# A change to a kernel

A Trainium2 kernel in raw Bass. Each change is traced through the code before it is run; then its result is given, and at the end why.

## The inputs

From the reference program:

~~~python
kernel_name = 'mk_adj_resnorm_d4_adj_r2_b09a2d'
~~~

The reference program's inputs, by name, type and shape:

~~~text
x: float32 [1354, 128]
adj: float32 [1354, 1354]
L0_gnn_Wq: float32 [1024, 128]
L0_gnn_Wk: float32 [1024, 128]
L0_gnn_Wv: float32 [1024, 128]
L0_gnn_Wo: float32 [128, 1024]
L1_gnn_W: float32 [128, 128]
L1_gnn_b: float32 [128]
L2_gnn_kernel: float32 [128, 128]
L2_gnn_bias: float32 [128]
L3_gnn_v_node_feats: float32 [4096, 128]
L3_gnn_uv_W1: float32 [128, 128]
L3_gnn_uv_b1: float32 [128]
L3_gnn_uv_W2: float32 [128, 128]
L3_gnn_uv_b2: float32 [128]
L3_gnn_uv_W3: float32 [128, 128]
L3_gnn_uv_b3: float32 [128]
L3_gnn_vu_W1: float32 [128, 128]
L3_gnn_vu_b1: float32 [128]
L3_gnn_vu_W2: float32 [128, 128]
L3_gnn_vu_b2: float32 [128]
L3_gnn_vu_W3: float32 [128, 128]
L3_gnn_vu_b3: float32 [128]
~~~

## The kernel

This version passes the check below. Parts that the changes do not touch are left out, as marked.

~~~python
from contextlib import ExitStack
import concourse.bass as bass
from concourse import mybir
F32 = mybir.dt.float32
BF16 = mybir.dt.bfloat16
ALU = mybir.AluOpType
ACT = mybir.ActivationFunctionType
AX = mybir.AxisListType
N = 1354
D = 128
H = 8
P = 128
T = -(-N // P)
NPAD = T * P
KROWS = -(-N // T)
NKEYS = [KROWS if t < N - T * (KROWS - 1) else KROWS - 1 for t in range(T)]
RP = [min(P, N - P * i) for i in range(T)]
G = N * D
SCALE = float(D) ** -0.5
EPS = 1e-5
HG = 4
NG = D // HG
CW = [452, 452, 450]
C0 = [0, 452, 904]
MW = 452
M0 = [0, 451, 902]
NC = len(CW)
STEPS = NC * T
PAIRS = HG * T * NC // 2
BATCHES = [(0, 4), (4, 4), (8, T - 8)]
SLOTS = PAIRS + len(BATCHES)
PARTS = 3
SROWS = PARTS * PARTS * H
ZROWS = 96
MAXROWS = ZROWS + PARTS
ALLROWS = MAXROWS + PARTS
V1 = H + 1
RING = 6
LAG = 4
ACT_LEAD = RING
DVE_LEAD = RING
AHEAD = 17
ADD, MUL, PE = "a", "m", "p"
KIND = "mammamammammammamammammammamammam"
assert len(KIND) == STEPS
A_PAIRS, P_PAIRS = 0, 4
STEP_PAIRS = {ADD: A_PAIRS, PE: P_PAIRS}
# ... lines 48 to 50 left out
PAIRS_IN = []
# ... lines 52 to 54 left out
PASS_PAIRS = [PAIRS_IN[(w - AHEAD) % STEPS] for w in range(STEPS)]
PAIR_FROM = [sum(PASS_PAIRS[:w]) for w in range(STEPS + 1)]
BATCH_END = [next(w for w in range(STEPS) if 2 * PAIR_FROM[w] >= (i + n) * HG * NC) for i, n in BATCHES[:-1]] + [STEPS]
ADDS = KIND.count(ADD)
EXPS = STEPS - ADDS
MULS = KIND.count(MUL)
A_PLANS = ["0123V", "01P23V", "0P12P3V"]
M_PLANS = ["0123V", "0P123V", "P01P23V", "P01P2P3V", "P0P1P2P3V"]
P_PLANS = ["0123V", "01P23V", "0P12P3V", "0P1P2P3V", "0P1P2P3PV"]
PLANS = {ADD: A_PLANS, MUL: M_PLANS, PE: P_PLANS}
def slot_of(z):
    g, w = divmod(z, STEPS)
    return 0 if z == 0 else SLOTS * g + PAIR_FROM[w] + sum(w > e for e in [0] + BATCH_END[:-1]) - 1
def batch_before(z):
    g, w = divmod(z, STEPS)
    if z and w == 0:
        return len(BATCHES) * g - 1
    return len(BATCHES) * g + BATCH_END.index(w) if w in BATCH_END else None
def plan(u, maxing):
    p = 9
    items = []
    for x in PLANS[kind(u)][PAIRS_IN[u % STEPS]]:
        if x != "P":
            items.append(x)
        elif maxing:
            p += 1
            items.append(p)
    return items
def adds_before(u):
    return u // STEPS * ADDS + KIND[: u % STEPS].count(ADD)
def muls_before(u):
    return u // STEPS * MULS + KIND[: u % STEPS].count(MUL)
def exps_before(u):
    return u // STEPS * (STEPS - ADDS) + (u % STEPS - KIND[: u % STEPS].count(ADD))
def slot(u):
    return u % (2 * STEPS) % RING
def last_user(u):
    return next(v for v in range(u - 1, u - 2 * RING - 1, -1) if slot(v) == slot(u))
def kind(u):
    return KIND[u % STEPS]
UV, VU = (2, 3, 4), (5, 6, 7)
PROPS = [("x", (0,), "silu"), ("out", (0,), "silu"), ("x", (1,), "relu"),
         ("x", UV, "leaky"), ("out", VU, "leaky"), ("out", UV, "leaky"), ("out", VU, "leaky"), ("out", UV, "leaky")]
NORM_AFTER = {1: 1, 2: 2, 7: 3}
def wave(layers):
    return [(st, c - st) for c in range(NC + layers) for st in range(layers + 1) if 0 <= c - st < NC]
def build(nc, x, adj, wqkv, wo, weights, biases, out):
    ctx = ExitStack()
    with ctx:
        def sem(name):
            return ctx.enter_context(nc.semaphore(name))
        def sb(name, shape, dt):
            return ctx.enter_context(nc.sbuf_tensor(name, shape, dt))
        qk_parts = nc.dram_tensor("qk_parts", [2, PARTS, H, G], BF16, kind="Internal").ap()
        v_rows = nc.dram_tensor("v_rows", [G * V1], F32, kind="Internal").ap()
        x_cols = nc.dram_tensor("x_cols", [D, N], F32, kind="Internal").ap()
        max_rows = [nc.dram_tensor(f"max_rows{b}", [PARTS, HG * n, P], BF16, kind="Internal").ap()
                    for b, (_, n) in enumerate(BATCHES)]
        att = nc.dram_tensor("att", [V1, G], F32, kind="Internal").ap()
        adjT = sb("adjT", [P, T, N], F32)
        ident = sb("ident", [P, P], F32)
        ident2 = sb("ident2", [P, P], F32)
        v_sb = sb("v_sb", [P, 2, HG, T * V1], F32)
        o_sb = sb("o_sb", [P, 2, 452], F32)
        maxes = sb("maxes", [P, 2 * PAIRS], F32)
        negmax = sb("negmax", [P, P], F32)
        rowrem = sb("rowrem", [16, P], F32)
        rowparts = sb("rowparts", [16, len(BATCHES), PARTS, P], BF16)
        biasrow = sb("biasrow", [PARTS, NPAD], BF16)
        ones3 = sb("ones3", [PARTS, KROWS], BF16)
        epst = sb("epst", [P, 1], F32)
        avg = sb("avg", [P, P], F32)
        EBSZ = MULS * 452
        QSZ, KSZ = 2 * HG * NPAD // 2, 2 * HG * N // 2
        RSZ = RING * HG * 452
        arena = sb("arena", [P, EBSZ + QSZ + KSZ + RSZ], F32)
        EB0, Q0, K0, R0 = 0, EBSZ, EBSZ + QSZ, EBSZ + QSZ + KSZ
        def carve(at, shape, rows=P, dt=F32):
            size = 1
            for n in shape:
                size *= n
            words = size if dt == F32 else size // 2
            v = arena[0:rows, at:at + words]
            if dt != F32:
                v = v.bitcast(dt)
            if len(shape) == 1:
                return v
            names = "abcd"[: len(shape)]
            return v.rearrange(f"p ({' '.join(names)}) -> p {' '.join(names)}",
                               **{k: n for k, n in zip(names, shape)})
        ebias = carve(EB0, [MULS, 452])
        q_sb = carve(Q0, [2, HG, NPAD], P, BF16)
        k_sb = carve(K0, [2, HG, N], P, BF16)
        ring = carve(R0, [RING, HG, 452])
        x_nat = carve(EB0, [T, D])
        wT = carve(EB0 + T * D, [3, 1024])
        rem = [carve(EB0 + T * D + 3072 + 1024 * i, [1024]) for i in range(2)]
        assert T * D + 3072 + 2048 <= EBSZ
        w_nat = carve(R0, [3, H, D])
        parts = [carve(R0 + 3072 + 1536 * i, [PARTS, 1024], P, BF16) for i in range(2)]
        v_out = [carve(R0 + 6144, [P, V1]), carve(EB0 + T * D + 5120, [P, V1])]
        xT0 = carve(R0 + 6144 + P * V1, [NPAD])
        adj_nat = [carve(R0 + NPAD * i, [NPAD]) for i in range(2)]
        assert 6144 + P * V1 + NPAD <= RSZ and T * D + 5120 + P * V1 <= EBSZ and 2 * NPAD <= 3072
        at = 0
        oT = carve(0, [H, N]); at += H * N
        o_nat = [carve(at + V1 * P * i, [V1, P]) for i in range(3)]; at += 3 * V1 * P
# ... lines 162 to 175 left out
        ps = ctx.enter_context(nc.psum_tensor("ps", [P, 8, 512], F32))
        ST_BANK, PV_BANK = 4, 7
        s_ident = sem("s_ident")
        w_loaded = [sem(f"w_loaded{i}") for i in range(3)]
        x_loaded = sem("x_loaded")
        small_loaded = sem("small_loaded")
        fill = sem("fill")
        wt_ready = sem("wt_ready")
        wt_read = sem("wt_read")
        proj_ready = sem("proj_ready")
        proj_read = sem("proj_read")
        rem1_ready = sem("rem1_ready")
        part2_ready = sem("part2_ready")
        part3_ready = sem("part3_ready")
        parts_stored = [sem(f"parts_stored{i}") for i in range(2)]
        v_stored = [sem(f"v_stored{i}") for i in range(2)]
        adj_loaded = [sem(f"adj_loaded{i}") for i in range(2)]
        adjt_ready = sem("adjt_ready")
        adjt_read = sem("adjt_read")
        bmax_ready = sem("bmax_ready")
        brow_ready = sem("brow_ready")
        brow_step = sem("brow_step")
        brow_copied = sem("brow_copied")
        bb_ready = sem("bb_ready")
        eb_sum = sem("eb_sum")
        eb_ready = sem("eb_ready")
        pv_clear = sem("pv_clear")
# ... lines 203 to 216 left out
        o_copied = sem("o_copied")
# ... lines 218 to 246 left out
        N_ADJ = 3
        TB = [(0, 4), (4, 4), (8, T - 8)]
        @block.sync
        def _(sp):
# ... lines 251 to 255 left out
            def load_adj(i):
                if i == 0:
                    sp.wait_ge(wt_ready, 9)
                    sp.wait_ge(wt_read, 9)
                    sp.dma_start(x_cols, xT0[:, 0:N]).then_inc(xt_stored, 16)
                if i >= 2:
                    sp.wait_ge(adjt_ready, N_ADJ * (i - 1))
                    sp.wait_ge(bmax_ready, i - 1)
                sp.dma_start(adj_nat[i % 2][0:RP[i], 0:N], adj[P * i:P * i + RP[i], :]).then_inc(adj_loaded[i % 2], 16)
            for i in range(2):
                load_adj(i)
            for i in range(T):
                r = RP[i]
                for w in range(2):
                    e = 2 * i + w
                    sp.wait_ge(part3_ready, e + 1)
                    for k in range(PARTS):
                        sp.dma_start(qk_parts[w, k, :, P * P * i:P * P * i + r * P].rearrange("h (r j) -> r h j", j=P),
                                     parts[e % 2][0:r, k, :].rearrange("p (h j) -> p h j", h=H)).then_inc(parts_stored[e % 2], 16)
                sp.wait_ge(proj_read, 3 * i + 3)
                sp.dma_start(v_rows[P * P * V1 * i:P * V1 * (P * i + r)].rearrange("(r j) -> r j", j=P * V1),
                             v_out[i % 2][0:r, :, :].rearrange("p j h -> p (j h)")).then_inc(v_stored[i % 2], 16)
            for i in range(2):
                sp.wait_ge(parts_stored[i], 48 * T)
                sp.wait_ge(v_stored[i], 16 * len(range(i, T, 2)))
            def load_qk(g, par):
                for b in range(PARTS):
                    sp.dma_start(q_sb[24 * b:24 * b + 24, par, :, 0:N],
                                 qk_parts[0].rearrange("k h g -> (k h) g")[:, bass.ds(g * (HG * N), HG * N)]
                                 .rearrange("r (a n) -> r a n", a=HG)).then_inc(qk_loaded[par], 16)
                    for a in range(PARTS):
                        sp.dma_start(k_sb[24 * b + 8 * a:24 * b + 8 * a + 8, par, :, :].rearrange("r a n -> r (a n)"),
                                     qk_parts[1, b, :, bass.ds(g * (HG * N), HG * N)]).then_inc(qk_loaded[par], 16)
            def load_v(g, par):
                src = v_rows[bass.ds(g * (HG * N * V1), HG * N * V1)].rearrange("(a m) -> a m", a=HG)
                full = (KROWS - 1) * T * V1
                sp.dma_start(v_sb[0:KROWS - 1, par, :, :],
                             src[:, 0:full].rearrange("a (p x) -> p a x", x=T * V1)).then_inc(v_loaded[par], 16)
                sp.dma_start(v_sb[KROWS - 1:KROWS, par, :, 0:V1], src[:, full:full + V1].rearrange("(o a) x -> o a x", o=1)).then_inc(v_loaded[par], 16)
            def maxrows(it, beta):
                gbase, b = divmod(beta, len(BATCHES))
                i0, n = BATCHES[b]
                sp.wait_ge(split_step, it * (6 * len(BATCHES)) + (3 * beta + 3))
                sp.dma_start(max_rows[b].rearrange("k x j -> x k j"), rowparts[0:HG * n, b, :, :]).then_inc(maxrow_stored, 16)
                sp.wait_ge(maxrow_stored, it * (32 * len(BATCHES)) + 16 * (beta + 1))
                sp.dma_start(q_sb[ZROWS:MAXROWS, gbase % 2, :, P * i0:P * (i0 + n)],
                             max_rows[b].rearrange("k (a i) j -> k a (i j)", a=HG)).then_inc(maxrow_loaded[b], 16)
            def store(g, q, c, cnt):
                sp.wait_ge(o_copied, cnt + 1)
                for a in range(HG):
                    sp.dma_start(att[:, bass.ds(g * (HG * N) + (a * N + C0[c]), CW[c])],
                                 o_sb[32 * a:32 * a + V1, q % 2, 0:CW[c]]).then_inc(o_stored[q % 2], 16)
            sp.wait_ge(fill, 4)
            load_qk(0, 0)
            load_qk(1, 1)
            load_v(0, 0)
            load_v(1, 1)
            for i in range(2, T):
                load_adj(i)
            sp.wait_ge(brow_step, 4)
            for k in range(PARTS):
                sp.dma_start(biasrow[k:k + 1, :].rearrange("o (i j) -> o i j", j=P), rowparts[0:T, 0, k, :]).then_inc(brow_copied, 16)
                for par in range(2):
                    for a in range(HG):
                        sp.dma_start(q_sb[MAXROWS + k:MAXROWS + k + 1, par, a, :].rearrange("o (i j) -> o i j", j=P),
                                     rowparts[0:T, 0, k, :]).then_inc(brow_copied, 16)
            maxrows(0, 0)
            def group(it, par, more_qk, more_max):
                g = it * 2 + par
                for c in range(NC - 1):
                    maxrows(it, 3 * par + c + 1)
                    store(g, NC * par + c, c, it * (2 * NC) + (NC * par + c + 1))
                if more_max:
                    maxrows(it, 3 * par + 3)
                if more_qk:
                    sp.wait_ge(st_ready, it * (2 * HG * STEPS) + HG * STEPS * (par + 1))
                    load_qk(g + 2, par)
                store(g, NC * par + 2, 2, it * (2 * NC) + (NC * par + 3))
                if more_qk:
                    sp.wait_ge(pv_done, it * (2 * STEPS) + STEPS * (par + 1))
                    load_v(g + 2, par)
# ... lines 337 to 360 left out
        def _(pool):
            nc.gpsimd.memset(ident[:], 0.0).then_inc(s_ident, 1)
            pool.wait_ge(s_ident, 1)
            nc.gpsimd.affine_select(out=ident[:], in_=ident[:], compare_op=ALU.not_equal, fill=1.0, base=0,
                                    pattern=[[-1, P]], channel_multiplier=1).then_inc(s_ident, 1)
            for e in range(2 * T):
                r = RP[e // 2]
                pool.wait_ge(rem1_ready, e + 1)
                nc.gpsimd.tensor_copy(parts[e % 2][0:r, 1, :], rem[e % 2][0:r, :]).then_inc(part2_ready, 1)
            pool.wait_ge(eb_ready, MULS)
            def mults(it, u):
                c, t = divmod(u % STEPS, T)
                pool.wait_ge(exps_done, it * (2 * HG * EXPS) + HG * (exps_before(u) + 1))
                w = ring[0:NKEYS[t], slot(u), :, 0:CW[c]]
                e = ebias[0:NKEYS[t], muls_before(u % STEPS), 0:CW[c]].unsqueeze(1).to_broadcast([NKEYS[t], HG, CW[c]])
                nc.gpsimd.tensor_tensor(w, w, e, ALU.mult).then_inc(mults_done, 1)
# ... lines 377 to 381 left out
        def _(act):
            for b in range(9):
                act.wait_ge(wt_ready, b + 1)
                if b < 3:
                    a = 512 * b
                    w = min(512, N - a)
                    nc.scalar.activation(xT0[:, a:a + w], ps[:, b % 8, 0:w], ACT.Copy).then_inc(wt_read, 1)
                else:
                    dst = wT[:, (b - 3) // 2, 512 * ((b - 3) % 2):512 * ((b - 3) % 2) + 512]
                    nc.scalar.activation(dst, ps[:, b % 8, :], ACT.Copy).then_inc(wt_read, 1)
            for i in range(T):
                r = RP[i]
                for w in range(3):
                    s = 3 * i + w
                    src = ps[0:r, 2 * (s % 4):2 * (s % 4) + 2, :].rearrange("p b n -> p (b n)")
                    act.wait_ge(proj_ready, s + 1)
                    if w < 2:
                        e = 2 * i + w
                        sc = SCALE if w == 0 else 1.0
                        if e >= 2:
                            act.wait_ge(part3_ready, e - 1)
                            act.wait_ge(parts_stored[e % 2], 48 * (e // 2))
                        nc.scalar.activation(rem[e % 2][0:r, :], src, ACT.Copy, scale=sc)
                        nc.scalar.activation(parts[e % 2][0:r, 0, :], src, ACT.Copy, scale=sc).then_inc(proj_read, 1)
                    else:
                        if i == 0:
                            act.wait_ge(fill, 1)
                        if i >= 2:
                            act.wait_ge(v_stored[i % 2], 16 * (i // 2))
                        nc.scalar.activation(v_out[i % 2][0:r, :, 0:H].rearrange("p j h -> p h j"),
                                             src.rearrange("p (h j) -> p h j", h=H), ACT.Copy).then_inc(proj_read, 1)
            for i in range(T):
                for b, (t0, nt) in enumerate(TB):
                    n = N_ADJ * i + b
                    act.wait_ge(adjt_ready, n + 1)
                    nc.scalar.activation(adjT[0:KROWS, t0:t0 + nt, P * i:P * i + RP[i]],
                                         ps[0:KROWS, n % 6, :].rearrange("p (t n) -> p t n", n=P)[:, 0:nt, 0:RP[i]],
                                         ACT.Copy).then_inc(adjt_read, 1)
            for m in range(MULS):
                act.wait_ge(eb_sum, m + 1)
                s = [s for s in range(STEPS) if kind(s) == MUL][m]
                e = ebias[0:NKEYS[s % T], m, 0:CW[s // T]]
# ... lines 424 to 435 left out
            def sbexps(it, u):
                if kind(u) != ADD:
                    return
                c, t = divmod(u % STEPS, T)
                act.wait_ge(adds_done, it * (2 * HG * ADDS) + HG * (adds_before(u) + 1))
                w = ring[0:NKEYS[t], slot(u), :, 0:CW[c]]
                nc.scalar.activation(w, w, ACT.Exp).then_inc(sbexp_done, 1)
            def copy_sums(it, q):
                act.wait_ge(pv_done, it * (2 * STEPS) + T * (q + 1))
                act.wait_ge(o_stored[q % 2], it * (64 * NC) + (64 * (q // 2) + 16))
                nc.scalar.activation(o_sb[0:96 + V1, q % 2, 0:CW[q % NC]], ps[0:96 + V1, PV_BANK, 0:CW[q % NC]],
                                     ACT.Copy).then_inc(o_copied, 1)
# ... lines 448 to 451 left out
            def body(it, last):
                for xx in range(2 * STEPS):
                    u = xx + ACT_LEAD
                    if xx % T == T - 1:
                        copy_sums(it, xx // T)
                    if u < 2 * STEPS or not last:
                        exps(it, u)
                    if u - 1 < 2 * STEPS or not last:
                        sbexps(it, u - 1)
# ... lines 461 to 475 left out
                def std(c):
                    act.wait_ge(var_ready, NC * k + c + 1)
                    nc.scalar.activation(sq[:, C0[c]:C0[c] + CW[c]], ps[:, 7, 0:CW[c]], ACT.Sqrt, bias=epst[:]).then_inc(std_ready, 1)
# ... lines 479 to 485 left out
            def naturals(k, rows):
                for b, (t0, nt) in enumerate(TB):
                    n = NC * k + b
                    act.wait_ge(nat_ready, n + 1)
                    nc.scalar.activation(nat[0:KROWS, t0:t0 + nt, :],
                                         ps[0:KROWS, 5 + b, 0:nt * D].rearrange("p (t d) -> p t d", d=D),
                                         ACT.Copy).then_inc(nat_read, 1)
# ... lines 493 to 514 left out
        def _(dve):
            def third(e):
                r = RP[e // 2]
                dve.wait_ge(part2_ready, e + 1)
                nc.vector.tensor_tensor(parts[e % 2][0:r, 2, :], rem[e % 2][0:r, :], parts[e % 2][0:r, 1, :],
                                        ALU.subtract).then_inc(part3_ready, 1)
            nc.vector.memset(v_out[0][:, :, H:V1], 1.0)
            nc.vector.memset(v_out[1][:, :, H:V1], 1.0)
            nc.vector.memset(avg[:], 1.0 / D)
            nc.vector.memset(epst[:], EPS)
            nc.vector.memset(ones3[:], 1.0).then_inc(fill, 1)
            nc.vector.memset(q_sb[0:64, :, :, N:NPAD], 0.0)
            nc.vector.memset(q_sb[64:96, :, :, :], 0.0).then_inc(fill, 1)
            nc.vector.memset(k_sb[64:96, :, :, :], 0.0)
            nc.vector.memset(k_sb[96:128, :, :, :], 1.0).then_inc(fill, 1)
            nc.vector.memset(v_sb[:], 0.0).then_inc(fill, 1)
            for i in range(2):
                nc.vector.memset(o_sb[:, i, :], 0.0).then_inc(o_stored[i], 16)
            for b in range(len(BATCHES)):
                nc.vector.memset(rowparts[:, b, :, :], 0.0).then_inc(maxrow_loaded[b], 16)
            dve.wait_ge(wt_ready, 9)
            for i in range(2):
                nc.vector.memset(adj_nat[i][:, N:NPAD], 0.0).then_inc(fill, 1)
            dve.wait_ge(s_ident, 2)
            nc.vector.tensor_scalar(ident2[:], ident[:], 2.0, None, ALU.mult).then_inc(fill, 1)
            for e in range(2 * T):
                i, w = divmod(e, 2)
                r = RP[i]
                dve.wait_ge(proj_read, 3 * i + w + 1)
                nc.vector.tensor_tensor(rem[e % 2][0:r, :], rem[e % 2][0:r, :], parts[e % 2][0:r, 0, :],
                                        ALU.subtract).then_inc(rem1_ready, 1)
                if e:
                    third(e - 1)
            third(2 * T - 1)
            nc.vector.memset(negmax[:], 0.0).then_inc(pv_clear, 1)
            dve.wait_ge(pv_clear, 1)
            for i in range(T):
                dve.wait_ge(adj_loaded[i % 2], 16 * (i // 2 + 1))
                nc.vector.tensor_reduce(negmax[0:RP[i], i:i + 1], adj_nat[i % 2][0:RP[i], 0:N], op=ALU.max,
                                        axis=AX.X, negate=True).then_inc(bmax_ready, 1)
            dve.wait_ge(brow_ready, 1)
            nc.vector.tensor_scalar(rowparts[0:T, 0, 0, :], ps[0:T, 6, 0:P], 2.0, None, ALU.mult).then_inc(brow_step, 1)
            dve.wait_ge(brow_step, 1)
            nc.vector.scalar_tensor_tensor(out=rowrem[0:T, :], in0=ps[0:T, 6, 0:P], scalar=2.0, in1=rowparts[0:T, 0, 0, :],
                                           op0=ALU.mult, op1=ALU.subtract).then_inc(brow_step, 1)
            dve.wait_ge(brow_step, 2)
            nc.vector.tensor_copy(rowparts[0:T, 0, 1, :], rowrem[0:T, :]).then_inc(brow_step, 1)
            dve.wait_ge(brow_step, 3)
            nc.vector.tensor_tensor(rowparts[0:T, 0, 2, :], rowrem[0:T, :], rowparts[0:T, 0, 1, :], ALU.subtract).then_inc(brow_step, 1)
            dve.wait_ge(v_stored[1], 16 * len(range(1, T, 2)))
            dve.wait_ge(adjt_read, N_ADJ * T)
            for m, s in enumerate(s for s in range(STEPS) if kind(s) == MUL):
                c, t = divmod(s, T)
                dve.wait_ge(bb_ready, c + 1)
                nc.vector.scalar_tensor_tensor(out=ebias[0:NKEYS[t], m, 0:CW[c]], in0=adjT[0:NKEYS[t], t, C0[c]:C0[c] + CW[c]],
                                               scalar=2.0, in1=ps[0:NKEYS[t], c, 0:CW[c]], op0=ALU.mult,
                                               op1=ALU.add).then_inc(eb_sum, 1)
            nc.vector.memset(ps[:, PV_BANK, :], 0.0).then_inc(o_copied, 1)
            def max_pair(it, z, p):
                sl = slot_of(z) + p
                col = 2 * (PAIR_FROM[z % STEPS] + p)
                dve.wait_ge(s_ready, it * (2 * SLOTS) + (sl + 1))
                nc.vector.tensor_reduce(maxes[:, col:col + 2], ps[:, 2 * (sl % 2):2 * (sl % 2) + 2, 0:MW], op=ALU.max,
                                        axis=AX.X).then_inc(s_read, 1)
            def batch_max(it, z):
                beta = batch_before(z + 1)
                if beta is None:
                    return
                i0, n = BATCHES[beta % 3]
                dve.wait_ge(s_read, it * (2 * SLOTS) + (slot_of(z) + PASS_PAIRS[z % STEPS]))
                nc.vector.tensor_reduce(negmax[:, 0:HG * n].rearrange("p (a i) -> p i a", i=n),
                                        maxes[:, HG * NC * i0:HG * NC * (i0 + n)].rearrange("p (i a c) -> p i a c", a=HG, c=NC),
                                        op=ALU.max, axis=AX.X, negate=True).then_inc(negmax_ready, 1)
            def split_max(it, z, sl):
                beta = batch_before(z)
                gbase, b = divmod(beta, len(BATCHES))
                n = HG * BATCHES[b][1]
                src = ps[0:n, 2 * (sl % 2), 0:P]
                dve.wait_ge(s_ready, it * (2 * SLOTS) + (sl + 1))
                if isinstance(it, int) and it == 0 and beta == 0:
                    dve.wait_ge(brow_copied, 16 * PARTS * (1 + 2 * HG))
                dve.wait_ge(maxrow_loaded[b], it * 32 + (16 * gbase + 16))
                nc.vector.tensor_copy(rowparts[0:n, b, 0, :], src).then_inc(split_step, 1)
                dve.wait_ge(split_step, it * (6 * len(BATCHES)) + (3 * beta + 1))
                nc.vector.tensor_tensor(rowrem[0:n, :], src, rowparts[0:n, b, 0, :], ALU.subtract).then_inc(s_read, 1)
                dve.wait_ge(s_read, it * (2 * SLOTS) + (sl + 1))
                nc.vector.tensor_copy(rowparts[0:n, b, 1, :], rowrem[0:n, :]).then_inc(split_step, 1)
                dve.wait_ge(split_step, it * (6 * len(BATCHES)) + (3 * beta + 2))
                nc.vector.tensor_tensor(rowparts[0:n, b, 2, :], rowrem[0:n, :], rowparts[0:n, b, 1, :],
                                        ALU.subtract).then_inc(split_step, 1)
# ... lines 605 to 614 left out
            def step(it, u, maxing, scoring=True):
                z = u + AHEAD
                for x in plan(u, maxing) if scoring else [p + 10 for p in range(PASS_PAIRS[z % STEPS])]:
                    if not isinstance(x, str):
                        max_pair(it, z, x - 10)
                    elif x != "V" and kind(u) == ADD:
                        add_bias(it, u, int(x))
                if maxing:
                    batch_max(it, z)
                if batch_before(z) is not None and (maxing or z == 2 * STEPS):
                    split_max(it, z, slot_of(z) + (PASS_PAIRS[z % STEPS] if maxing else 0))
            for u in range(-AHEAD, 0):
                step(0, u, True, False)
            for u in range(DVE_LEAD):
                step(0, u, True)
            with dve.Fori(0, NG // 2 - 1) as it:
                for xx in range(2 * STEPS):
# ... lines 632 to 645 left out
                def close(c):
                    cs = slice(C0[c], C0[c] + CW[c])
                    dve.wait_ge(std_ready, NC * k + c + 1)
                    nc.vector.reciprocal(sq[:, cs], sq[:, cs]).then_inc(inv_ready, 1)
                    dve.wait_ge(inv_ready, NC * k + c + 1)
                    nc.vector.tensor_tensor(xT[:, cs], cen[:, cs], sq[:, cs], ALU.mult).then_inc(x_ready, 1)
# ... lines 652 to 661 left out
            def projected(c):
                dve.wait_ge(y_ready, c + 1)
                return ps[:, 6 + c % 2, 0:CW[c]] if c < 2 else ps[:, 0, 0:CW[c]]
# ... lines 665 to 689 left out
        def _(pe):
            pe.wait_ge(s_ident, 2)
            for b in range(9):
# ... lines 693 to 698 left out
                for q in range(4):
# ... lines 700 to 706 left out
                    last = nc.tensor.transpose(ps[:, b % 8, P * q:P * q + r], src, ident[0:r, 0:r])
                last.then_inc(wt_ready, 1)
            pe.wait_ge(wt_read, 9)
            for i in range(T):
                for w in range(3):
                    s = 3 * i + w
                    if s >= 4:
                        pe.wait_ge(proj_read, s - 3)
                    for h in range(2):
                        last = nc.tensor.matmul(ps[0:RP[i], 2 * (s % 4) + h, :], xT0[:, P * i:P * i + RP[i]],
                                                wT[:, w, 512 * h:512 * h + 512], start=True, stop=True)
                    last.then_inc(proj_ready, 1)
            pe.wait_ge(proj_read, 3 * T)
            for i in range(T):
                pe.wait_ge(adj_loaded[i % 2], 16 * (i // 2 + 1))
                if i == 0:
                    pe.wait_ge(fill, 7)
                cols = adj_nat[i % 2][0:RP[i], 0:T * KROWS].rearrange("p (m t) -> p t m", t=T)
                for b, (t0, nt) in enumerate(TB):
                    n = N_ADJ * i + b
                    if n >= 6:
                        pe.wait_ge(adjt_read, n - 5)
                    for t in range(t0, t0 + nt):
                        last = nc.tensor.transpose(ps[0:KROWS, n % 6, P * (t - t0):P * (t - t0) + RP[i]], cols[:, t, :],
                                                   ident[0:RP[i], 0:RP[i]])
                    last.then_inc(adjt_ready, 1)
            pe.wait_ge(bmax_ready, T)
            nc.tensor.transpose(ps[:, 6, 0:P], negmax[:], ident[:]).then_inc(brow_ready, 1)
            pe.wait_ge(brow_copied, 16 * PARTS * (1 + 2 * HG))
            pe.wait_ge(adjt_read, N_ADJ * T)
            for c in range(NC):
                nc.tensor.matmul(ps[0:KROWS, c, 0:CW[c]], ones3[:], biasrow[:, C0[c]:C0[c] + CW[c]], start=True,
                                 stop=True).then_inc(bb_ready, 1)
            def score_pair(it, z, p):
                gbase, w = divmod(z, STEPS)
                par = gbase % 2
                sl = slot_of(z) + p
                if not (isinstance(it, int) and it == 0 and sl < 2):
                    pe.wait_ge(s_read, it * (2 * SLOTS) + (sl - 1))
                if PAIR_FROM[w] + p == 0:
                    pe.wait_ge(qk_loaded[par], it * 192 + 192 * (gbase // 2 + 1))
                for e in range(2):
                    i, rest = divmod(2 * (PAIR_FROM[w] + p) + e, HG * NC)
                    a, c = divmod(rest, NC)
                    last = nc.tensor.matmul(ps[:, 2 * (sl % 2) + e, 0:MW], q_sb[0:ZROWS, par, a, P * i:P * i + P],
                                            k_sb[0:ZROWS, par, a, M0[c]:M0[c] + MW], start=True, stop=True)
                last.then_inc(s_ready, 1)
            def turn_max(it, z, sl):
                pe.wait_ge(s_read, it * (2 * SLOTS) + (sl - 1))
                pe.wait_ge(negmax_ready, it * (2 * len(BATCHES)) + (batch_before(z) + 1))
                nc.tensor.transpose(ps[:, 2 * (sl % 2), 0:P], negmax[:], ident[:]).then_inc(s_ready, 1)
            def scores(it, u, a):
                s = u % STEPS
                par = u // STEPS % 2
                c, t = divmod(s, T)
                rows = MAXROWS if kind(u) == MUL else ALLROWS
                if t == 0 and a == 0:
                    pe.wait_ge(maxrow_loaded[c], it * 32 + (16 * (u // STEPS + 1) + 16))
                j = HG * u + a
                jb = j - 3
                if jb >= 0 or not isinstance(it, int) or it > 0:
                    ub = jb // HG
                    if kind(ub) != ADD:
                        pe.wait_ge(exps_done, it * (2 * HG * EXPS) + (HG * exps_before(ub) + jb % HG + 1))
                    else:
                        pe.wait_ge(adds_done, it * (2 * HG * ADDS) + (HG * adds_before(ub) + jb % HG + 1))
                bank = ps[0:NKEYS[t], ST_BANK + j % 3, 0:CW[c]]
                last = nc.tensor.matmul(bank, k_sb[0:rows, par, a, t:t + T * (NKEYS[t] - 1) + 1:T],
                                        q_sb[0:rows, par, a, C0[c]:C0[c] + CW[c]], start=True, stop=kind(u) != PE)
                if kind(u) == PE:
                    last = nc.tensor.matmul(bank, ident2[0:NKEYS[t], 0:NKEYS[t]], adjT[0:NKEYS[t], t, C0[c]:C0[c] + CW[c]],
                                            start=False, stop=True)
                last.then_inc(st_ready, 1)
# ... lines 780 to 798 left out
            def step(it, u, maxing, scoring, with_values):
                z = u + AHEAD
                for x in plan(u, maxing):
                    if not isinstance(x, str):
                        score_pair(it, z, x - 10)
                    elif x == "V":
                        if with_values:
                            values(it, u - LAG)
                    elif scoring:
                        scores(it, u, int(x))
                if batch_before(z) is not None and (maxing or z == 2 * STEPS):
                    turn_max(it, z, slot_of(z) + (PASS_PAIRS[z % STEPS] if maxing else 0))
            pe.wait_ge(eb_sum, MULS)
            pe.wait_ge(brow_step, 2)
            for u in range(-AHEAD, 0):
                step(0, u, True, False, False)
            for u in range(LAG):
                step(0, u, True, True, False)
            with pe.Fori(0, NG // 2 - 1) as it:
                for xx in range(2 * STEPS):
# ... lines 819 to 846 left out
                def var(c):
                    pe.wait_ge(sq_ready, NC * k + c + 1)
                    if c:
                        pe.wait_ge(std_ready, NC * k + c)
                    nc.tensor.matmul(ps[:, 7, 0:CW[c]], avg[:], sq[:, C0[c]:C0[c] + CW[c]], start=True, stop=True).then_inc(var_ready, 1)
# ... lines 852 to 859 left out
            def naturals(k, src):
                cols = src[:, 0:T * KROWS].rearrange("p (m t) -> p t m", t=T)
                for b, (t0, nt) in enumerate(TB):
                    for t in range(t0, t0 + nt):
                        last = nc.tensor.transpose(ps[0:KROWS, 5 + b, P * (t - t0):P * (t - t0) + D], cols[:, t, :], ident[:])
                    last.then_inc(nat_ready, 1)
# ... lines 866 to 905 left out
def dense_index(k, st, c):
    before = sum(NC * len(layers) for _, layers, _ in PROPS[:k])
    order = [x for x in wave(len(PROPS[k][1])) if x[0]]
    return before + order.index((st, c))
def lk_before(dense):
    n = 0
    total = 0
    for _, layers, fn in PROPS:
        size = NC * len(layers)
        take = min(size, max(0, dense - total))
        if fn == "leaky":
            n += take
        total += size
    return n
_WEIGHTS = ["L1_gnn_W", "L2_gnn_kernel"] + [f"L3_gnn_{d}_W{i}" for d in ("uv", "vu") for i in (1, 2, 3)]
_BIASES = ["L1_gnn_b", "L2_gnn_bias"] + [f"L3_gnn_{d}_b{i}" for d in ("uv", "vu") for i in (1, 2, 3)]
def kernel(**inputs):
# ... lines 923 to 927 left out
    def arg(name):
        a = np.ascontiguousarray(inputs[name])
        arrays["in_" + name] = a
        return nc.dram_tensor("in_" + name, a.shape, mybir.dt.from_np(a.dtype), kind="ExternalInput").ap()
# ... lines 932 to 936 left out
    out = nc.dram_tensor("out", (N, D), F32, kind="ExternalOutput").ap()
# ... lines 938 to 941 left out
~~~

## The check

Each version is built for the chip and then run in the instruction-level simulator with its race detector on. The run must end, and the outputs must be finite and agree with the reference within bounds. A version can fail by a data race, a semaphore race, a deadlock, NaN or inf, wrong values, a read of memory that it has not written, or a refusal by the build. The simulator fills memory that was never written with NaN and refuses most reads of bytes that still belong to an earlier tile.

## Change 1, to the kernel above

~~~diff
--- before.py
+++ after.py
@@ -30,6 +30,7 @@
 BATCHES = [(0, 4), (4, 4), (8, T - 8)]
 SLOTS = PAIRS + len(BATCHES)
 PARTS = 3
+SPLITS = 3
 SROWS = PARTS * PARTS * H
 ZROWS = 96
 MAXROWS = ZROWS + PARTS
@@ -41,7 +42,7 @@
 DVE_LEAD = RING
 AHEAD = 17
 ADD, MUL, PE = "a", "m", "p"
-KIND = "mammamammammammamammammammamammam"
+KIND = "mammammammamammammammamammammamma"
 assert len(KIND) == STEPS
 A_PAIRS, P_PAIRS = 0, 4
 STEP_PAIRS = {ADD: A_PAIRS, PE: P_PAIRS}
@@ -148,14 +149,14 @@
         ring = carve(R0, [RING, HG, 452])
         x_nat = carve(EB0, [T, D])
         wT = carve(EB0 + T * D, [3, 1024])
-        rem = [carve(EB0 + T * D + 3072 + 1024 * i, [1024]) for i in range(2)]
-        assert T * D + 3072 + 2048 <= EBSZ
+        rem = [carve(EB0 + T * D + 3072 + 1024 * i, [1024]) for i in range(SPLITS)]
         w_nat = carve(R0, [3, H, D])
-        parts = [carve(R0 + 3072 + 1536 * i, [PARTS, 1024], P, BF16) for i in range(2)]
-        v_out = [carve(R0 + 6144, [P, V1]), carve(EB0 + T * D + 5120, [P, V1])]
-        xT0 = carve(R0 + 6144 + P * V1, [NPAD])
+        parts = [carve(R0 + 3072 + 1536 * i, [PARTS, 1024], P, BF16) for i in range(SPLITS)]
+        VO0, VO1 = 3072 + 1536 * SPLITS, T * D + 3072 + 1024 * SPLITS
+        v_out = [carve(R0 + VO0, [P, V1]), carve(EB0 + VO1, [P, V1])]
+        xT0 = carve(R0 + VO0 + P * V1, [NPAD])
         adj_nat = [carve(R0 + NPAD * i, [NPAD]) for i in range(2)]
-        assert 6144 + P * V1 + NPAD <= RSZ and T * D + 5120 + P * V1 <= EBSZ and 2 * NPAD <= 3072
+        assert VO0 + P * V1 + NPAD <= RSZ and VO1 + P * V1 <= EBSZ and 2 * NPAD <= 3072
         at = 0
         oT = carve(0, [H, N]); at += H * N
         o_nat = [carve(at + V1 * P * i, [V1, P]) for i in range(3)]; at += 3 * V1 * P
@@ -180,6 +181,7 @@
         x_loaded = sem("x_loaded")
         small_loaded = sem("small_loaded")
         fill = sem("fill")
+        spare_rows = sem("spare_rows")
         wt_ready = sem("wt_ready")
         wt_read = sem("wt_read")
         proj_ready = sem("proj_ready")
@@ -187,7 +189,7 @@
         rem1_ready = sem("rem1_ready")
         part2_ready = sem("part2_ready")
         part3_ready = sem("part3_ready")
-        parts_stored = [sem(f"parts_stored{i}") for i in range(2)]
+        parts_stored = [sem(f"parts_stored{i}") for i in range(SPLITS)]
         v_stored = [sem(f"v_stored{i}") for i in range(2)]
         adj_loaded = [sem(f"adj_loaded{i}") for i in range(2)]
         adjt_ready = sem("adjt_ready")
@@ -196,6 +198,7 @@
         brow_ready = sem("brow_ready")
         brow_step = sem("brow_step")
         brow_copied = sem("brow_copied")
+        brow_spread = sem("brow_spread")
         bb_ready = sem("bb_ready")
         eb_sum = sem("eb_sum")
         eb_ready = sem("eb_ready")
@@ -271,12 +274,15 @@
                     sp.wait_ge(part3_ready, e + 1)
                     for k in range(PARTS):
                         sp.dma_start(qk_parts[w, k, :, P * P * i:P * P * i + r * P].rearrange("h (r j) -> r h j", j=P),
-                                     parts[e % 2][0:r, k, :].rearrange("p (h j) -> p h j", h=H)).then_inc(parts_stored[e % 2], 16)
+                                     parts[e % SPLITS][0:r, k, :].rearrange("p (h j) -> p h j", h=H)).then_inc(parts_stored[e % SPLITS], 16)
                 sp.wait_ge(proj_read, 3 * i + 3)
                 sp.dma_start(v_rows[P * P * V1 * i:P * V1 * (P * i + r)].rearrange("(r j) -> r j", j=P * V1),
                              v_out[i % 2][0:r, :, :].rearrange("p j h -> p (j h)")).then_inc(v_stored[i % 2], 16)
+                if i + 2 < T:
+                    load_adj(i + 2)
+            for i in range(SPLITS):
+                sp.wait_ge(parts_stored[i], 48 * len(range(i, 2 * T, SPLITS)))
             for i in range(2):
-                sp.wait_ge(parts_stored[i], 48 * T)
                 sp.wait_ge(v_stored[i], 16 * len(range(i, T, 2)))
             def load_qk(g, par):
                 for b in range(PARTS):
@@ -305,21 +311,19 @@
                 for a in range(HG):
                     sp.dma_start(att[:, bass.ds(g * (HG * N) + (a * N + C0[c]), CW[c])],
                                  o_sb[32 * a:32 * a + V1, q % 2, 0:CW[c]]).then_inc(o_stored[q % 2], 16)
-            sp.wait_ge(fill, 4)
+            sp.wait_ge(spare_rows, 5)
             load_qk(0, 0)
-            load_qk(1, 1)
             load_v(0, 0)
-            load_v(1, 1)
-            for i in range(2, T):
-                load_adj(i)
             sp.wait_ge(brow_step, 4)
             for k in range(PARTS):
                 sp.dma_start(biasrow[k:k + 1, :].rearrange("o (i j) -> o i j", j=P), rowparts[0:T, 0, k, :]).then_inc(brow_copied, 16)
-                for par in range(2):
-                    for a in range(HG):
-                        sp.dma_start(q_sb[MAXROWS + k:MAXROWS + k + 1, par, a, :].rearrange("o (i j) -> o i j", j=P),
-                                     rowparts[0:T, 0, k, :]).then_inc(brow_copied, 16)
+            sp.wait_ge(brow_copied, 16 * PARTS)
+            sp.dma_start(q_sb[MAXROWS:ALLROWS, :, :, :].rearrange("k g a n -> k (g a) n"),
+                         biasrow[:].unsqueeze(1).to_broadcast([PARTS, 2 * HG, NPAD])).then_inc(brow_spread, 16)
+            sp.wait_ge(brow_spread, 16)
+            load_qk(1, 1)
             maxrows(0, 0)
+            load_v(1, 1)
             def group(it, par, more_qk, more_max):
                 g = it * 2 + par
                 for c in range(NC - 1):
@@ -363,10 +367,12 @@
             pool.wait_ge(s_ident, 1)
             nc.gpsimd.affine_select(out=ident[:], in_=ident[:], compare_op=ALU.not_equal, fill=1.0, base=0,
                                     pattern=[[-1, P]], channel_multiplier=1).then_inc(s_ident, 1)
-            for e in range(2 * T):
-                r = RP[e // 2]
-                pool.wait_ge(rem1_ready, e + 1)
-                nc.gpsimd.tensor_copy(parts[e % 2][0:r, 1, :], rem[e % 2][0:r, :]).then_inc(part2_ready, 1)
+            fills = [(q_sb[0:64, :, :, N:NPAD], 0.0), (q_sb[64:96, :, :, :], 0.0), (k_sb[64:96, :, :, :], 0.0),
+                     (k_sb[96:128, :, :, :], 1.0), (v_sb[:], 0.0)]
+            for n, (dst, value) in enumerate(fills):
+                if n:
+                    pool.wait_ge(spare_rows, n)
+                nc.gpsimd.memset(dst, value).then_inc(spare_rows, 1)
             pool.wait_ge(eb_ready, MULS)
             def mults(it, u):
                 c, t = divmod(u % STEPS, T)
@@ -389,20 +395,26 @@
                 else:
                     dst = wT[:, (b - 3) // 2, 512 * ((b - 3) % 2):512 * ((b - 3) % 2) + 512]
                     nc.scalar.activation(dst, ps[:, b % 8, :], ACT.Copy).then_inc(wt_read, 1)
+            def second(e):
+                r = RP[e // 2]
+                act.wait_ge(rem1_ready, e + 1)
+                nc.scalar.activation(parts[e % SPLITS][0:r, 1, :], rem[e % SPLITS][0:r, :], ACT.Copy).then_inc(part2_ready, 1)
             for i in range(T):
                 r = RP[i]
                 for w in range(3):
                     s = 3 * i + w
-                    src = ps[0:r, 2 * (s % 4):2 * (s % 4) + 2, :].rearrange("p b n -> p (b n)")
+                    src = ps[0:r, 2 * (s % 2):2 * (s % 2) + 2, :].rearrange("p b n -> p (b n)")
                     act.wait_ge(proj_ready, s + 1)
                     if w < 2:
                         e = 2 * i + w
                         sc = SCALE if w == 0 else 1.0
-                        if e >= 2:
-                            act.wait_ge(part3_ready, e - 1)
-                            act.wait_ge(parts_stored[e % 2], 48 * (e // 2))
-                        nc.scalar.activation(rem[e % 2][0:r, :], src, ACT.Copy, scale=sc)
-                        nc.scalar.activation(parts[e % 2][0:r, 0, :], src, ACT.Copy, scale=sc).then_inc(proj_read, 1)
+                        if e >= SPLITS:
+                            act.wait_ge(part3_ready, e - SPLITS + 1)
+                            act.wait_ge(parts_stored[e % SPLITS], 48 * (e // SPLITS))
+                        nc.scalar.activation(rem[e % SPLITS][0:r, :], src, ACT.Copy, scale=sc)
+                        nc.scalar.activation(parts[e % SPLITS][0:r, 0, :], src, ACT.Copy, scale=sc).then_inc(proj_read, 1)
+                        if e:
+                            second(e - 1)
                     else:
                         if i == 0:
                             act.wait_ge(fill, 1)
@@ -410,13 +422,13 @@
                             act.wait_ge(v_stored[i % 2], 16 * (i // 2))
                         nc.scalar.activation(v_out[i % 2][0:r, :, 0:H].rearrange("p j h -> p h j"),
                                              src.rearrange("p (h j) -> p h j", h=H), ACT.Copy).then_inc(proj_read, 1)
-            for i in range(T):
                 for b, (t0, nt) in enumerate(TB):
                     n = N_ADJ * i + b
                     act.wait_ge(adjt_ready, n + 1)
                     nc.scalar.activation(adjT[0:KROWS, t0:t0 + nt, P * i:P * i + RP[i]],
-                                         ps[0:KROWS, n % 6, :].rearrange("p (t n) -> p t n", n=P)[:, 0:nt, 0:RP[i]],
+                                         ps[0:KROWS, 4 + n % 3, :].rearrange("p (t n) -> p t n", n=P)[:, 0:nt, 0:RP[i]],
                                          ACT.Copy).then_inc(adjt_read, 1)
+            second(2 * T - 1)
             for m in range(MULS):
                 act.wait_ge(eb_sum, m + 1)
                 s = [s for s in range(STEPS) if kind(s) == MUL][m]
@@ -516,18 +528,13 @@
             def third(e):
                 r = RP[e // 2]
                 dve.wait_ge(part2_ready, e + 1)
-                nc.vector.tensor_tensor(parts[e % 2][0:r, 2, :], rem[e % 2][0:r, :], parts[e % 2][0:r, 1, :],
+                nc.vector.tensor_tensor(parts[e % SPLITS][0:r, 2, :], rem[e % SPLITS][0:r, :], parts[e % SPLITS][0:r, 1, :],
                                         ALU.subtract).then_inc(part3_ready, 1)
             nc.vector.memset(v_out[0][:, :, H:V1], 1.0)
             nc.vector.memset(v_out[1][:, :, H:V1], 1.0)
             nc.vector.memset(avg[:], 1.0 / D)
             nc.vector.memset(epst[:], EPS)
             nc.vector.memset(ones3[:], 1.0).then_inc(fill, 1)
-            nc.vector.memset(q_sb[0:64, :, :, N:NPAD], 0.0)
-            nc.vector.memset(q_sb[64:96, :, :, :], 0.0).then_inc(fill, 1)
-            nc.vector.memset(k_sb[64:96, :, :, :], 0.0)
-            nc.vector.memset(k_sb[96:128, :, :, :], 1.0).then_inc(fill, 1)
-            nc.vector.memset(v_sb[:], 0.0).then_inc(fill, 1)
             for i in range(2):
                 nc.vector.memset(o_sb[:, i, :], 0.0).then_inc(o_stored[i], 16)
             for b in range(len(BATCHES)):
@@ -537,39 +544,30 @@
                 nc.vector.memset(adj_nat[i][:, N:NPAD], 0.0).then_inc(fill, 1)
             dve.wait_ge(s_ident, 2)
             nc.vector.tensor_scalar(ident2[:], ident[:], 2.0, None, ALU.mult).then_inc(fill, 1)
+            nc.vector.memset(negmax[:], 0.0).then_inc(pv_clear, 1)
+            dve.wait_ge(pv_clear, 1)
             for e in range(2 * T):
                 i, w = divmod(e, 2)
                 r = RP[i]
                 dve.wait_ge(proj_read, 3 * i + w + 1)
-                nc.vector.tensor_tensor(rem[e % 2][0:r, :], rem[e % 2][0:r, :], parts[e % 2][0:r, 0, :],
+                nc.vector.tensor_tensor(rem[e % SPLITS][0:r, :], rem[e % SPLITS][0:r, :], parts[e % SPLITS][0:r, 0, :],
                                         ALU.subtract).then_inc(rem1_ready, 1)
                 if e:
                     third(e - 1)
+                if w == 1:
+                    dve.wait_ge(adj_loaded[i % 2], 16 * (i // 2 + 1))
+                    nc.vector.tensor_reduce(negmax[0:RP[i], i:i + 1], adj_nat[i % 2][0:RP[i], 0:N], op=ALU.max,
+                                            axis=AX.X, negate=True).then_inc(bmax_ready, 1)
             third(2 * T - 1)
-            nc.vector.memset(negmax[:], 0.0).then_inc(pv_clear, 1)
-            dve.wait_ge(pv_clear, 1)
-            for i in range(T):
-                dve.wait_ge(adj_loaded[i % 2], 16 * (i // 2 + 1))
-                nc.vector.tensor_reduce(negmax[0:RP[i], i:i + 1], adj_nat[i % 2][0:RP[i], 0:N], op=ALU.max,
-                                        axis=AX.X, negate=True).then_inc(bmax_ready, 1)
             dve.wait_ge(brow_ready, 1)
-            nc.vector.tensor_scalar(rowparts[0:T, 0, 0, :], ps[0:T, 6, 0:P], 2.0, None, ALU.mult).then_inc(brow_step, 1)
+            nc.vector.tensor_scalar(rowparts[0:T, 0, 0, :], ps[0:T, 7, 0:P], 2.0, None, ALU.mult).then_inc(brow_step, 1)
             dve.wait_ge(brow_step, 1)
-            nc.vector.scalar_tensor_tensor(out=rowrem[0:T, :], in0=ps[0:T, 6, 0:P], scalar=2.0, in1=rowparts[0:T, 0, 0, :],
+            nc.vector.scalar_tensor_tensor(out=rowrem[0:T, :], in0=ps[0:T, 7, 0:P], scalar=2.0, in1=rowparts[0:T, 0, 0, :],
                                            op0=ALU.mult, op1=ALU.subtract).then_inc(brow_step, 1)
             dve.wait_ge(brow_step, 2)
             nc.vector.tensor_copy(rowparts[0:T, 0, 1, :], rowrem[0:T, :]).then_inc(brow_step, 1)
             dve.wait_ge(brow_step, 3)
             nc.vector.tensor_tensor(rowparts[0:T, 0, 2, :], rowrem[0:T, :], rowparts[0:T, 0, 1, :], ALU.subtract).then_inc(brow_step, 1)
-            dve.wait_ge(v_stored[1], 16 * len(range(1, T, 2)))
-            dve.wait_ge(adjt_read, N_ADJ * T)
-            for m, s in enumerate(s for s in range(STEPS) if kind(s) == MUL):
-                c, t = divmod(s, T)
-                dve.wait_ge(bb_ready, c + 1)
-                nc.vector.scalar_tensor_tensor(out=ebias[0:NKEYS[t], m, 0:CW[c]], in0=adjT[0:NKEYS[t], t, C0[c]:C0[c] + CW[c]],
-                                               scalar=2.0, in1=ps[0:NKEYS[t], c, 0:CW[c]], op0=ALU.mult,
-                                               op1=ALU.add).then_inc(eb_sum, 1)
-            nc.vector.memset(ps[:, PV_BANK, :], 0.0).then_inc(o_copied, 1)
             def max_pair(it, z, p):
                 sl = slot_of(z) + p
                 col = 2 * (PAIR_FROM[z % STEPS] + p)
@@ -592,7 +590,7 @@
                 src = ps[0:n, 2 * (sl % 2), 0:P]
                 dve.wait_ge(s_ready, it * (2 * SLOTS) + (sl + 1))
                 if isinstance(it, int) and it == 0 and beta == 0:
-                    dve.wait_ge(brow_copied, 16 * PARTS * (1 + 2 * HG))
+                    dve.wait_ge(brow_copied, 16 * PARTS)
                 dve.wait_ge(maxrow_loaded[b], it * 32 + (16 * gbase + 16))
                 nc.vector.tensor_copy(rowparts[0:n, b, 0, :], src).then_inc(split_step, 1)
                 dve.wait_ge(split_step, it * (6 * len(BATCHES)) + (3 * beta + 1))
@@ -625,6 +623,15 @@
                     split_max(it, z, slot_of(z) + (PASS_PAIRS[z % STEPS] if maxing else 0))
             for u in range(-AHEAD, 0):
                 step(0, u, True, False)
+            dve.wait_ge(v_stored[1], 16 * len(range(1, T, 2)))
+            dve.wait_ge(adjt_read, N_ADJ * T)
+            for m, s in enumerate(s for s in range(STEPS) if kind(s) == MUL):
+                c, t = divmod(s, T)
+                dve.wait_ge(bb_ready, c + 1)
+                nc.vector.scalar_tensor_tensor(out=ebias[0:NKEYS[t], m, 0:CW[c]], in0=adjT[0:NKEYS[t], t, C0[c]:C0[c] + CW[c]],
+                                               scalar=2.0, in1=ps[0:NKEYS[t], ST_BANK + c, 0:CW[c]], op0=ALU.mult,
+                                               op1=ALU.add).then_inc(eb_sum, 1)
+            nc.vector.memset(ps[:, PV_BANK, :], 0.0).then_inc(o_copied, 1)
             for u in range(DVE_LEAD):
                 step(0, u, True)
             with dve.Fori(0, NG // 2 - 1) as it:
@@ -710,33 +717,26 @@
             for i in range(T):
                 for w in range(3):
                     s = 3 * i + w
-                    if s >= 4:
-                        pe.wait_ge(proj_read, s - 3)
+                    if s >= 2:
+                        pe.wait_ge(proj_read, s - 1)
                     for h in range(2):
-                        last = nc.tensor.matmul(ps[0:RP[i], 2 * (s % 4) + h, :], xT0[:, P * i:P * i + RP[i]],
+                        last = nc.tensor.matmul(ps[0:RP[i], 2 * (s % 2) + h, :], xT0[:, P * i:P * i + RP[i]],
                                                 wT[:, w, 512 * h:512 * h + 512], start=True, stop=True)
                     last.then_inc(proj_ready, 1)
-            pe.wait_ge(proj_read, 3 * T)
-            for i in range(T):
                 pe.wait_ge(adj_loaded[i % 2], 16 * (i // 2 + 1))
                 if i == 0:
-                    pe.wait_ge(fill, 7)
+                    pe.wait_ge(fill, 4)
                 cols = adj_nat[i % 2][0:RP[i], 0:T * KROWS].rearrange("p (m t) -> p t m", t=T)
                 for b, (t0, nt) in enumerate(TB):
                     n = N_ADJ * i + b
-                    if n >= 6:
-                        pe.wait_ge(adjt_read, n - 5)
+                    if n >= 3:
+                        pe.wait_ge(adjt_read, n - 2)
                     for t in range(t0, t0 + nt):
-                        last = nc.tensor.transpose(ps[0:KROWS, n % 6, P * (t - t0):P * (t - t0) + RP[i]], cols[:, t, :],
+                        last = nc.tensor.transpose(ps[0:KROWS, 4 + n % 3, P * (t - t0):P * (t - t0) + RP[i]], cols[:, t, :],
                                                    ident[0:RP[i], 0:RP[i]])
                     last.then_inc(adjt_ready, 1)
             pe.wait_ge(bmax_ready, T)
-            nc.tensor.transpose(ps[:, 6, 0:P], negmax[:], ident[:]).then_inc(brow_ready, 1)
-            pe.wait_ge(brow_copied, 16 * PARTS * (1 + 2 * HG))
-            pe.wait_ge(adjt_read, N_ADJ * T)
-            for c in range(NC):
-                nc.tensor.matmul(ps[0:KROWS, c, 0:CW[c]], ones3[:], biasrow[:, C0[c]:C0[c] + CW[c]], start=True,
-                                 stop=True).then_inc(bb_ready, 1)
+            nc.tensor.transpose(ps[:, 7, 0:P], negmax[:], ident[:]).then_inc(brow_ready, 1)
             def score_pair(it, z, p):
                 gbase, w = divmod(z, STEPS)
                 par = gbase % 2
@@ -808,10 +808,14 @@
                         scores(it, u, int(x))
                 if batch_before(z) is not None and (maxing or z == 2 * STEPS):
                     turn_max(it, z, slot_of(z) + (PASS_PAIRS[z % STEPS] if maxing else 0))
-            pe.wait_ge(eb_sum, MULS)
-            pe.wait_ge(brow_step, 2)
             for u in range(-AHEAD, 0):
                 step(0, u, True, False, False)
+            pe.wait_ge(brow_copied, 16 * PARTS)
+            pe.wait_ge(adjt_read, N_ADJ * T)
+            for c in range(NC):
+                nc.tensor.matmul(ps[0:KROWS, ST_BANK + c, 0:CW[c]], ones3[:], biasrow[:, C0[c]:C0[c] + CW[c]], start=True,
+                                 stop=True).then_inc(bb_ready, 1)
+            pe.wait_ge(eb_sum, MULS)
             for u in range(LAG):
                 step(0, u, True, True, False)
             with pe.Fori(0, NG // 2 - 1) as it:
~~~

### Trace

1. Hunks in order.
   - `SPLITS = 3`; `KIND` reordered.
   - Arena: three `rem`, three `parts`; `v_out` and `xT0` moved.
   - New semaphores `spare_rows`, `brow_spread`; three `parts_stored`.
   - Sync: adjacency loads join the store loop; one `brow_spread` DMA replaces 24 row copies; `load_qk(1,1)` and `load_v(1,1)` later.
   - Pool: the `q_sb`/`k_sb`/`v_sb` fills replace the second-part copy.
   - ACT: `second(e)` added; projections in banks 0-3, adjT copies in banks 4-6, interleaved per tile.
   - DVE: fills leave, reduces interleave, row maxima read bank 7, the ebias block moves behind the pre-steps.
   - PE: the same interleave; bias matmuls in `ST_BANK + c` behind the pre-steps.

2. `KIND`. T = 11 and STEPS = 33. The two strings have equal length by matching characters, and the old one meets the assert, so the new one does. The "m" count is also equal (at least 20). No two "a" are neighbours, also across the wrap (ends "a", begins "m"). The lines that build `PAIRS_IN` are left out; `plan` and `PASS_PAIRS` use the same table on both engines.

3. Arena. `VO0` = 3072+4608 = 7680; plus 1152 plus 1408 is 10240, against RSZ = 10848. `VO1` = 1408+3072+3072 = 7552; plus 1152 is 8704, against EBSZ of at least 20·452 = 9040. `rem[2]` covers 6528..7552 and `parts[2]` covers 6144..7680. Nothing overlaps, and `adj_nat` (2816) stays below `parts[0]` at 3072. The total arena does not grow.

4. Three-deep splits. For e = 3 ACT waits `part3_ready` 1 and `parts_stored[0]` 48; for e = 4, 2 and 48; for e = 21, 19 and `parts_stored[0]` 336, seven earlier stores. `third(e-3)` follows `second(e-3)`, so both readers of `rem` are done. The final counts are 8, 7 and 7 uses of 22. `second(e)` waits `rem1_ready` e+1, `third(e)` waits `part2_ready` e+1: the chain is complete, including `second(21)` after the loop.

5. Does the interleave deadlock? Sync iteration 0 needs `part3_ready` 2, so `third(1)`, which DVE reaches at e = 2 after `proj_read` 4. That is tile 1, w = 0; PE gets there after transposing adjacency tile 0, loaded at the start. ACT copies adjT tile 0, then does e = 2 and `second(1)`. Sync then issues tile 2 after `adjt_ready` 3 and `bmax_ready` 1. For a middle iteration i, `third(2i+1)` needs the projection of tile i+1, hence adjacency tile i, issued in iteration i-2. ACT at e = 2i+2 waits for the store of e = 2i-1, from iteration i-1. `v_stored` for tile i comes from iteration i-2. At the end, tile 10 is issued in iteration 8, and `second(21)` and `third(21)` release iteration 10. Every dependence points backward, so no cycle.

6. Banks in setup. `s >= 2` waits `proj_read` s-1, so s-2 has been read before banks `2*(s%2)` are rewritten. `n >= 3` waits `adjt_read` n-2, so bank `4 + n % 3` is free. Bank 7 was last used by weight transpose b = 7, covered by `wt_read` 9. The Trainium skill's PSUM page lets different engines work in different banks, and banks 0-3, 4-6 and 7 are disjoint.

7. PE dropped `pe.wait_ge(proj_read, 3 * T)`: may scores overwrite banks that ACT still reads? The first score waits `qk_loaded` 192. Sync issues that load only after `sp.wait_ge(proj_read, 3 * i + 3)` for i = 10, which is 33. That orders it.

8. `fill` now counts 1 (ones3), 2 (`adj_nat`) and 1 (ident2): 4, matching PE's wait. ACT's `fill` 1 still follows both `v_out` memsets in DVE's FIFO.

9. Pool fills write SBUF only, from partitions 0, 64 and 96. Sync waits `spare_rows` 5 before any load over rows 64-71 or `v_sb`; the readers follow those loads, so the pad and constant rows are written first.

10. `brow_spread` writes rows 99-101 over all 8·1408 columns from `biasrow`, fully written by 11·128 values per part after `brow_copied` 48. A repeated source is legal for a DMA by the Trainium skill's DMA page; the destination names each element once. PE no longer waits for these rows directly: are ADD scores with `ALLROWS` early? `scores` at c = 0 waits `maxrow_loaded[0]` at 32: 16 from the memset, 16 from `maxrows(0, 0)`, which Sync issues after `sp.wait_ge(brow_spread, 16)`. That closes it.

11. `split_max` overwrites `rowparts` batch 0 after `brow_copied` 48. The only remaining readers of the old values are the three `biasrow` copies, so the smaller count is right. `negmax` is rewritten by `batch_max` only after DVE saw `brow_ready`.

12. Pre-steps before the ebias block: PE and DVE both run z = 0..16, PE without values or scores, and need each other's `s_ready`, `s_read` and `negmax_ready` only. Sync's `maxrows(0, 0)` waits `split_step` 3, and no pre-step waits on it. Then PE runs the bias matmuls (after `adjt_read` 33, banks 4-6), DVE reads them after `bb_ready`, and PE waits `eb_sum` before scores use those banks.

13. ebias overwrites `wT`, `rem` and `v_out[1]`. `adjt_read` 33 comes after ACT's read of s = 32, so PE is done with `wT`; `third(21)` is done with `rem`; `v_stored[1]` covers `v_out[1]`. The ring's first writer, ACT, follows `eb_sum`, which follows `brow_copied`, which Sync starts after all `parts_stored` and `v_stored`.

14. The bank 7 memset follows DVE's own reads of that bank. The first wait in `values` is left out, but the memset and its `o_copied` increment are kept.

15. No fault was found. The riskiest access is the PE read of bias rows 99-101 without its own wait, closed by `sp.wait_ge(brow_spread, 16)` ahead of `maxrows(0, 0)`. The remaining risk lies in left-out lines that depend on `KIND`. The forecast is a pass.

Verdict before the run: it passes the check (chance of passing: 82 in 100).

### Result

The version passed the check.

## Why change 1 passed

A near version failed with a data race:

~~~text
RaceCondition: Serialization hazard (Pool instruction with Q7 core 4 writing SBUF partitions 64-79 then Pool instruction with Q7 core 0 writing SBUF partitions 64-79): the earlier instruction is Pool instruction #7 and engine Pool is only synchronized with Pool instructions through #5 when the current instruction issues; two Q7 cores both reading, or both writing, the same 16 SBUF partitions at the same time can corrupt data and hang the Pool engine (seen on trn2 hardware). Make the Pool engine wait for the earlier instruction's completion before it issues the current one.
Earlier instruction:
[cut]
~~~

From that version to this one (the hunks that bear on the fault; 6 others are left out):

~~~diff
--- before.py
+++ after.py
@@ -368,9 +368,10 @@
             nc.gpsimd.affine_select(out=ident[:], in_=ident[:], compare_op=ALU.not_equal, fill=1.0, base=0,
                                     pattern=[[-1, P]], channel_multiplier=1).then_inc(s_ident, 1)
-            nc.gpsimd.memset(q_sb[0:64, :, :, N:NPAD], 0.0).then_inc(spare_rows, 1)
-            nc.gpsimd.memset(q_sb[64:96, :, :, :], 0.0).then_inc(spare_rows, 1)
-            nc.gpsimd.memset(k_sb[64:96, :, :, :], 0.0).then_inc(spare_rows, 1)
-            nc.gpsimd.memset(k_sb[96:128, :, :, :], 1.0).then_inc(spare_rows, 1)
-            nc.gpsimd.memset(v_sb[:], 0.0).then_inc(spare_rows, 1)
+            fills = [(q_sb[0:64, :, :, N:NPAD], 0.0), (q_sb[64:96, :, :, :], 0.0), (k_sb[64:96, :, :, :], 0.0),
+                     (k_sb[96:128, :, :, :], 1.0), (v_sb[:], 0.0)]
+            for n, (dst, value) in enumerate(fills):
+                if n:
+                    pool.wait_ge(spare_rows, n)
+                nc.gpsimd.memset(dst, value).then_inc(spare_rows, 1)
             pool.wait_ge(eb_ready, MULS)
             def mults(it, u):
~~~

The place most easily broken is the new Pool fill sequence. Counting Q7 cores from the operand's start partition, `affine_select` on `ident` (start 0) has core 4 on partitions 64-79. The memset of `q_sb[64:96, :, :, :]` has core 0 there, and so has `k_sb[64:96, :, :, :]`. `v_sb[:]` goes back to start 0, so core 6 follows core 0 on partitions 96-111.

The near version issued all five memsets after `affine_select` with no wait. Its message, core 4 then core 0 writing 64-79, fits only a start-0 write followed by a start-64 write. The likely pair is `affine_select` and the `q_sb[64:96, ...]` memset, since the `ident` memset is already waited for through `s_ident`.

In the passing version `pool.wait_ge(spare_rows, n)` precedes every fill but the first. That first fill starts at 0 and keeps the core map of `affine_select`. Its completion needs all eight cores, by the Trainium skill's GPSIMD page, so the wait for 1 also covers `affine_select`. The rule comes from the message; the same page warns that consecutive Pool instructions are no barrier between cores. The kernel before the change did these fills on VectorE. The chip was not run.

The trace in hindsight. The forecast was right. The verdict rested on steps 3 to 7 and 10 to 13, whose recounts hold: 10240 and 8704 words, 8, 7 and 7 stores, 33 reads, 48 and 32 on the semaphores. Step 9 gave the start partitions 0, 64 and 96 but tested only the consumers of the fills, never Pool against Pool, so the real risk was left open; step 15 named another access as the riskiest. Step 2 rested on left-out lines for `PAIRS_IN`, step 14 for `values`; the pass settles in simulation the doubt about `KIND`.

To carry over. When fills move to GpSimd, list each Pool instruction's start partition and look for a completion wait wherever two Pool instructions, consecutive or not, put different Q7 cores on the same 16 partitions, both reading or both writing, including against the instructions before the new block.
